# A change to a kernel

A Trainium2 kernel in raw Bass. Each change is traced through the code before it is run; then its result is given, and at the end why.

## The inputs

From the reference program:

~~~python
kernel_name = 'mk_conv_seq_d2_conv_nchw512_0d2925'
_drawn_inputs = setup_inputs
def setup_inputs(seed: int = 0):
    np.random.seed(seed)
    _w = jnp.asarray
    def _rec_inputs():
        import jax
        import jax.numpy as jnp
        _gk = jax.random.key(seed)
        x = 7.22e-05 + 1 * jax.random.normal(jax.random.fold_in(_gk, 1), (4, 512, 64, 64), jnp.float32)
        return x
    x = _rec_inputs()
    def _L0_conv_setup():
        import jax, jax.numpy as jnp
        import numpy as np
        B, C, H, W = (4, 512, 64, 64)
        CI = C // 4
        key = jax.random.key(seed)
        ks = jax.random.split(key, 9)
        s = 1.0 / np.sqrt(C)
        si = 1.0 / np.sqrt(CI)
        return {'x': jax.random.normal(ks[0], (B, C, H, W), dtype=jnp.float32), 'wq': jax.random.uniform(ks[1], (CI, C), jnp.float32, -s, s), 'bq': jax.random.uniform(ks[2], (CI,), jnp.float32, -s, s), 'wk': jax.random.uniform(ks[3], (CI, C), jnp.float32, -s, s), 'bk': jax.random.uniform(ks[4], (CI,), jnp.float32, -s, s), 'wv': jax.random.uniform(ks[5], (CI, C), jnp.float32, -s, s), 'bv': jax.random.uniform(ks[6], (CI,), jnp.float32, -s, s), 'wo': jax.random.uniform(ks[7], (C, CI), jnp.float32, -si, si), 'bo': jax.random.uniform(ks[8], (C,), jnp.float32, -si, si)}
    _L0_conv_all = _L0_conv_setup()
    _L0_conv_in = {k: v for k, v in _L0_conv_all.items() if k in ('wq', 'bq', 'wk', 'bk', 'wv', 'bv', 'wo', 'bo', )}
    del _L0_conv_all
    def _L1_conv_setup():
        import jax, jax.numpy as jnp
        import numpy as np
        CB = 4
        CD = 128
        key = jax.random.key(seed)
        kx, kw = jax.random.split(key)
        x = jax.random.normal(kx, (8, 512, 128, 128), dtype=jnp.float32)
        wc = jax.random.normal(kw, (CB, CD, CD), dtype=jnp.float32) * 0.02
        return {'x': x, 'wc': wc}
    _L1_conv_all = _L1_conv_setup()
    _L1_conv_in = {k: v for k, v in _L1_conv_all.items() if k in ('wc', )}
    del _L1_conv_all
    return {
        "x": x,
        "L0_conv_wq": _L0_conv_in["wq"],
        "L0_conv_bq": _L0_conv_in["bq"],
        "L0_conv_wk": _L0_conv_in["wk"],
        "L0_conv_bk": _L0_conv_in["bk"],
        "L0_conv_wv": _L0_conv_in["wv"],
        "L0_conv_bv": _L0_conv_in["bv"],
        "L0_conv_wo": _L0_conv_in["wo"],
        "L0_conv_bo": _L0_conv_in["bo"],
        "L1_conv_wc": _L1_conv_in["wc"],
    }
def setup_inputs(seed=0):
    import zlib
    import numpy as np
    out = dict(_drawn_inputs(seed))
    spreads = {}
    factors = {'L0_conv_bq': 4.046, 'L0_conv_bk': 8.0, 'L0_conv_bv': 3.607}
    for name, (base, spread) in spreads.items():
        noise = np.random.default_rng([zlib.crc32(name.encode()), seed]).standard_normal(out[name].shape)
        drawn = base * np.exp(spread * noise) if base else spread * noise
        out[name] = jnp.asarray(drawn.astype(out[name].dtype))
    for name, factor in factors.items():
        out[name] = (out[name] * factor).astype(out[name].dtype)
    return out
~~~

## The kernel

This version passes the check below. Parts that the changes do not touch are left out, as marked.

~~~python
import concourse.bass as bass
from concourse import mybir
from contextlib import ExitStack
def attention_conv_kernel(nc: bass.Bass, x: bass.AP, wq: bass.AP, bq: bass.AP, wk: bass.AP,
                          bk: bass.AP, wv: bass.AP, bv: bass.AP, wo: bass.AP, bo: bass.AP,
                          wc: bass.AP, out: bass.AP):
    fp32 = mybir.dt.float32
    fp32r = mybir.dt.float32r
    ALU = mybir.AluOpType
    ACT = mybir.ActivationFunctionType
    AX = mybir.AxisListType
    B, C, H, W = x.shape
    N = H * W
    P = 128
    CT = C // P
    QC = 512
    CHUNKS = N // QC
    PAIRS = N // P // 2
    PT = QC // P
    G = B * CHUNKS
    LAST = PAIRS - 1
    SPLIT = 3
    TILES = SPLIT * CHUNKS
    START = CT
    assert wq.shape[0] == P and wc.shape[1] == P and PAIRS == 2 * CHUNKS and B >= 3 and CT == PT == 4
    x_v = x.rearrange("b (c p) h w -> p b c (h w)", p=P)
    out_v = out.rearrange("b (c p) h w -> p b c (h w)", p=P)
    q_dram = [nc.dram_tensor(f"q_{part}_scratch", [G, P, QC], fp32, kind="Internal").ap()
              for part in ("hi", "lo")]
    k_dram = [nc.dram_tensor(f"k_{part}_scratch", [G, P, QC], fp32, kind="Internal").ap()
              for part in ("hi", "lo")]
    v_dram = [nc.dram_tensor(f"v_{part}_scratch", [G, P, SPLIT * P], fp32, kind="Internal").ap()
              for part in ("hi", "lo")]
    vn_dram = nc.dram_tensor("v_nat_scratch", [G, P, P], fp32, kind="Internal").ap()
    ctx = ExitStack()
    with ctx:
        def sb(name, shape, dt=fp32):
            return ctx.enter_context(nc.sbuf_tensor(name, shape, dt))
        def sem(name):
            return ctx.enter_context(nc.semaphore(name))
# ... lines 41 to 52 left out
        ones = sb("ones", [P, 1])
        s_sb = sb("s_sb", [P, PAIRS, 2, QC])
# ... lines 55 to 59 left out
        xs_lo = sb("xs_lo", [P, CT, QC], fp32r)
        k_hi = sb("k_hi", [P, N], fp32r)
        k_lo = sb("k_lo", [P, N], fp32r)
        v_nat = sb("v_nat", [P, CHUNKS, P])
        v_hi = sb("v_hi", [P, SPLIT * CHUNKS, P], fp32r)
        v_lo = sb("v_lo", [P, SPLIT * CHUNKS, P], fp32r)
        q_hi = sb("q_hi", [P, QC], fp32r)
        q_lo = sb("q_lo", [P, QC], fp32r)
        stage_hi = sb("stage_hi", [P, QC], fp32r)
        stage_lo = sb("stage_lo", [P, QC], fp32r)
        stage_nat = sb("stage_nat", [P, P])
        even_hi = sb("even_hi", [P, 2, QC], fp32r)
        even_lo = sb("even_lo", [P, 2, QC], fp32r)
        odd_hi = sb("odd_hi", [P, QC], fp32r)
        odd_lo = sb("odd_lo", [P, QC], fp32r)
        odd_nat = sb("odd_nat", [P, QC])
        max_sb = sb("max_sb", [P, 2, QC])
        max_col = sb("max_col", [P, PT])
        max_all = sb("max_all", [P, QC])
        sum_sb = sb("sum_sb", [P, 2, QC])
        nat_sum = sb("nat_sum", [P, QC])
        warm = sb("warm", [P, 1])
        rsum_col = sb("rsum_col", [P, PT])
        rsum_all = sb("rsum_all", [P, QC])
        a_sb = sb("a_sb", [P, QC])
        a_hi = sb("a_hi", [P, QC], fp32r)
        a_lo = sb("a_lo", [P, QC], fp32r)
        def bank(name, shape):
            return ctx.enter_context(nc.psum_tensor(name, shape, fp32))
        s_ps = bank("s_ps", [P, 2, 2, QC])
        p_ps = bank("p_ps", [P, 2, QC])
        pv_ps = bank("pv_ps", [P, QC])
        w_ps = bank("w_ps", [P, QC])
# ... lines 93 to 114 left out
        v_loaded = [sem(f"v_loaded{t}") for t in range(CHUNKS)]
        q_spilled = sem("q_spilled")
        k_spilled = sem("k_spilled")
        v_spilled = sem("v_spilled")
# ... lines 119 to 125 left out
        q_hi_done = sem("q_hi_done")
        q_lo_done = sem("q_lo_done")
        v_hi_done = sem("v_hi_done")
        v_nat_done = sem("v_nat_done")
        v_lo_done = sem("v_lo_done")
        s_ready = sem("s_ready")
        s_saved = sem("s_saved")
# ... lines 133 to 138 left out
        first_sub_done = sem("first_sub_done")
        sub_done = sem("sub_done")
        exps_done = sem("exps_done")
        expn_done = sem("expn_done")
        p_lo_done = sem("p_lo_done")
        sums_done = sem("sums_done")
        natsum_done = sem("natsum_done")
        half_total = sem("half_total")
        pv_done = sem("pv_done")
        total_done = sem("total_done")
        sumc_ready = sem("sumc_ready")
# ... lines 150 to 152 left out
        a_done = sem("a_done")
        a_hi_done = sem("a_hi_done")
        a_lo_done = sem("a_lo_done")
        y_ready = sem("y_ready")
        y_saved = sem("y_saved")
        SETUP_STEPS = 3 + CT + 1
        LOADS2 = 2 + CT
        V_AT = 2
        V_OUT_AT = 6
        K_AT = {7: (0,), 8: (1, 2), 9: (3,)}
        K_OUT_AT = 10
        Q_AT = {11: (0,), 12: (1, 2), 13: (3,)}
        Q_OUT_AT = 14
        Y_LOAD_AT = 10
        A_AT = 3
        XS_AT = 5
        NAT_LAG = 3
        def tiles(p):
            i = SPLIT * (p // 2)
            return [(i + 2, 0)] if p % 2 else [(i, 0), (i + 1, 1)]
        block = ctx.enter_context(nc.Block())
        @block.sync
        def _(sp):
            def x_part(n, c):
                return x_v[:, n // CHUNKS, c, (n % CHUNKS) * QC:(n % CHUNKS + 1) * QC]
# ... lines 178 to 184 left out
            def spill_k(n):
                sp.wait_ge(k_lo_done, n + 1)
                sp.dma_start(k_dram[0][n], stage_hi[:, :].bitcast(fp32)).then_inc(k_spilled, 16)
                sp.dma_start(k_dram[1][n], stage_lo[:, :].bitcast(fp32)).then_inc(k_spilled, 16)
            def spill_v(n):
                sp.wait_ge(v_lo_done, n + 1)
                sp.dma_start(v_dram[0][n], stage_hi[:, 0:SPLIT * P].bitcast(fp32)).then_inc(v_spilled, 16)
                sp.dma_start(v_dram[1][n], stage_lo[:, 0:SPLIT * P].bitcast(fp32)).then_inc(v_spilled, 16)
                sp.dma_start(vn_dram[n], stage_nat[:, :]).then_inc(v_spilled, 16)
            def load_q(m):
                sp.wait_ge(q_spilled, 32 * m)
                sp.wait_ge(s_ready, PAIRS * m)
                sp.dma_start(q_hi[:, :].bitcast(fp32), q_dram[0][m]).then_inc(q_loaded, 16)
                sp.dma_start(q_lo[:, :].bitcast(fp32), q_dram[1][m]).then_inc(q_loaded, 16)
            def reload_k(n):
                t = n % CHUNKS
                sp.wait_ge(s_ready, PAIRS * (n - t - 1) + 2 * t + 2)
                sp.wait_ge(k_spilled, 32 * (n - CHUNKS + 1))
                sp.dma_start(k_hi[:, t * QC:(t + 1) * QC].bitcast(fp32), k_dram[0][n]).then_inc(k_loaded[t], 16)
                sp.dma_start(k_lo[:, t * QC:(t + 1) * QC].bitcast(fp32), k_dram[1][n]).then_inc(k_loaded[t], 16)
            def reload_v(n):
                t = n % CHUNKS
                sp.wait_ge(pv_done, PAIRS * (n - t - 1) + 2 * t + 2)
                sp.wait_ge(v_spilled, 48 * (n - CHUNKS + 1))
                part = slice(SPLIT * t, SPLIT * (t + 1))
                sp.dma_start(v_hi[:, part, :].rearrange("p a c -> p (a c)").bitcast(fp32), v_dram[0][n])\
                  .then_inc(v_loaded[t], 16)
                sp.dma_start(v_lo[:, part, :].rearrange("p a c -> p (a c)").bitcast(fp32), v_dram[1][n])\
                  .then_inc(v_loaded[t], 16)
                sp.dma_start(v_nat[:, t, :], vn_dram[n]).then_inc(v_loaded[t], 16)
            def load_xk(g):
                n = g + CHUNKS
                for c in range(CT):
                    if g >= 2:
                        sp.wait_ge(y_stored[c], 16 * (g - 1))
                    elif g == 1:
                        sp.wait_ge(vx_ready, n)
                        sp.wait_ge(xs_lo_done, CT * (n - 1) + c + 1)
                    sp.dma_start(x_raw[:, c, :], x_part(n, c)).then_inc(xk_loaded[c], 16)
# ... lines 224 to 236 left out
            def period(g):
                t = g % CHUNKS
                project = g < G - CHUNKS
                more = g < G - CHUNKS
                n = g + CHUNKS
                if project:
                    load_xk(g)
                for p in range(PAIRS):
                    if g and p == Y_LOAD_AT:
                        load_xy(g - 1, project)
                    if project and p == V_OUT_AT:
                        spill_v(n)
                    if project and p == K_OUT_AT:
                        spill_k(n)
                    if project and p == Q_OUT_AT:
                        spill_q(n)
                    if more and p % 2 and p < LAST and t == CHUNKS - 2:
                        reload_k(g + 2 + p // 2)
                    if more and p == K_OUT_AT and t == CHUNKS - 1:
                        reload_k(g + CHUNKS)
                    if more and p % 2 == 0 and p and t == CHUNKS - 1:
                        reload_v(g + p // 2)
                if g == G - 1:
                    sp.wait_ge(expn_done, CHUNKS * g + 1)
                    sp.dma_start(x_last, x_v[:, g // CHUNKS, :, t * QC:(t + 1) * QC])\
                      .then_inc(x_last_loaded, 16)
                if g:
                    store(g - 1, 0, x_raw)
                if g + 2 < G:
                    load_q(g + 2)
                if g:
                    for c in range(1, CT):
                        store(g - 1, c, x_raw)
                if more and t == CHUNKS - 1:
                    reload_v(g + CHUNKS)
# ... lines 272 to 298 left out
        def _(pe):
# ... lines 300 to 327 left out
            def split_product(o, a_lo, a_hi, b_lo, b_hi, start, stop):
                pe.matmul(o, a_lo, b_hi, start=start, stop=False)
                pe.matmul(o, a_hi, b_lo, start=False, stop=False)
                return pe.matmul(o, a_hi, b_hi, start=False, stop=stop)
# ... lines 332 to 347 left out
            def scores(p, m):
                for h in range(2):
                    keys = slice((2 * p + h) * P, (2 * p + h + 1) * P)
                    mm = split_product(s_ps[:, p % 2, h, :], k_lo[:, keys], k_hi[:, keys],
                                       q_lo[:, :], q_hi[:, :], start=True, stop=True)
                mm.then_inc(s_ready, 1)
            def values(p, g):
                for i, h in tiles(p):
                    lo, hi = (odd_lo[:, :], odd_hi[:, :]) if p % 2 else (even_lo[:, h, :], even_hi[:, h, :])
                    pe.wait_ge(p_lo_done, TILES * g + i + 1)
                    mm = split_product(pv_ps[:, :], v_lo[:, i, :], v_hi[:, i, :], lo, hi,
                                       start=(i == 0), stop=False)
                if p % 2:
                    pe.wait_ge(expn_done, CHUNKS * g + p // 2 + 1)
                    mm = pe.matmul(pv_ps[:, :], v_nat[:, p // 2, :], odd_nat[:, :], start=False,
                                   stop=(p == LAST))
                mm.then_inc(pv_done, 1)
            def layer2(c, m, of, to):
                pe.matmul(to, M_sb[:, c, :], of[:, c, :], start=True, stop=False)
                split_product(to, woM_lo[:, c, :], woM_hi[:, c, :], a_lo[:, :], a_hi[:, :],
                              start=False, stop=True).then_inc(y_ready, 1)
            def max_transpose(m):
                pe.wait_ge(max_folded, m + 1)
# ... lines 371 to 381 left out
            def sum_columns(g):
                pe.wait_ge(total_done, g + 1)
                for k in range(PT):
                    mm = pe.matmul(sumc_ps[:, k:k + 1], sum_sb[:, 0, k * P:(k + 1) * P], ones[:, :],
                                   start=True, stop=True)
                mm.then_inc(sumc_ready, 1)
            def sum_broadcast(g):
                pe.wait_ge(rcol_done, g + 1)
                broadcast_column(sumb_ps, rsum_col).then_inc(sumb_ready, 1)
            def period(g, first=False, ahead=True, project=True, new_k=None, new_v=None):
                n = g + CHUNKS
                y = not first
                for p in range(PAIRS):
# ... lines 395 to 402 left out
                    if ahead:
# ... lines 404 to 409 left out
                        if p >= 2:
                            pe.wait_ge(max_done, PAIRS * (g + 1) + p - 1)
                        if new_k is not None and p % 2 == 0:
                            pe.wait_ge(k_loaded[p // 2], 32 * new_k)
                        scores(p, g + 1)
                    if 0 < p and (p < LAST or not ahead):
                        if p == 1 and y:
                            pe.wait_ge(a_done, g)
                        if new_v is not None and p % 2:
                            pe.wait_ge(v_loaded[p // 2], 48 * new_v)
                        values(p - 1, g)
                    if project and V_AT <= p < V_AT + PT:
                        if p == V_AT:
# ... lines 423 to 453 left out
                sum_columns(g)
                if ahead:
                    if new_v is not None:
                        pe.wait_ge(v_loaded[CHUNKS - 1], 48 * new_v)
                    values(LAST - 1, g)
                sum_broadcast(g)
                if ahead:
                    values(LAST, g)
# ... lines 462 to 511 left out
        def _(act):
            act.sem_inc(y_saved, START)
            def split_x(c, of):
                act.activation(xs_hi[:, c, :], of[:, c, :], ACT.Copy).then_inc(xs_hi_done, 1)
            def keys(n, to):
                act.wait_ge(kx_ready, n + 1)
                act.activation(to, w_ps[:, :], ACT.Identity, bias=bk_c[:, :]).then_inc(k_hi_done, 1)
            def queries(n, of, to):
                act.wait_ge(xs_used, CT * (n + 1))
                act.activation(to, of, ACT.Identity, bias=bq_c[:, :]).then_inc(q_hi_done, 1)
            def new_values(n, of, to, to_nat):
                act.wait_ge(vx_ready, n + 1)
                act.activation(to, of[:, 0:SPLIT * P], ACT.Copy).then_inc(v_hi_done, 1)
                act.activation(to_nat, of[:, SPLIT * P:QC], ACT.Copy).then_inc(v_nat_done, 1)
            def save(p, m):
                act.wait_ge(s_ready, PAIRS * m + p + 1)
                act.activation(s_sb[:, p, :, :], s_ps[:, p % 2, :, :], ACT.Copy).then_inc(s_saved, 1)
            def exp_hi(p, g, first):
                if p == 0:
                    act.wait_ge(first_sub_done, g + 1)
                if not first or p >= 2:
                    act.wait_ge(pv_done, PAIRS * g + p - 1)
                if p == 0:
                    act.activation(even_hi[:, 0, :], s_sb[:, 0, 0, :], ACT.Exp)
                    if not first:
                        sum_copy(g - 1)
                act.wait_ge(sub_done, PAIRS * g + p + 1)
                if p == 0:
                    act.activation(even_hi[:, 1, :], s_sb[:, 0, 1, :], ACT.Exp)
                elif p % 2 == 0:
                    act.activation(even_hi[:, :, :], s_sb[:, p, :, :], ACT.Exp)
                else:
                    act.activation(odd_hi[:, :], s_sb[:, p, 0, :], ACT.Exp)
            def exp_whole(p, g, first):
                for i, h in tiles(p):
                    if not first or i >= 2:
                        act.wait_ge(sums_done, TILES * g + i - 1)
                    elif i == 0:
                        act.wait_ge(v_lo_done, CHUNKS)
                        act.wait_ge(q_lo_done, CHUNKS)
                    act.activation(p_ps[:, i % 2, :], s_sb[:, p, h, :], ACT.Exp).then_inc(exps_done, 1)
                if p % 2:
                    if not first or p > 1:
                        act.wait_ge(natsum_done, CHUNKS * g + p // 2)
                    act.activation(odd_nat[:, :], s_sb[:, p, 1, :], ACT.Exp).then_inc(expn_done, 1)
            def layer2(c, m, to, of):
                act.wait_ge(y_ready, CT * m + c + 1)
                act.activation(to[:, c, :], of, ACT.Gelu, bias=y_bias[:, c:c + 1]).then_inc(y_saved, 1)
            def max_copy(m):
                act.wait_ge(maxb_ready, m + 1)
                act.activation(max_all[:, :], maxb_ps, ACT.Copy).then_inc(maxb_saved, 1)
            def sum_copy(g):
                act.wait_ge(sumb_ready, g + 1)
                act.activation(rsum_all[:, :], sumb_ps, ACT.Copy).then_inc(rsum_saved, 1)
            def split_a(g):
                act.wait_ge(a_done, g + 1)
                act.activation(a_hi[:, :], a_sb[:, :], ACT.Copy).then_inc(a_hi_done, 1)
            def period(g, first=False, ahead=True, project=True):
                n = g + CHUNKS
                y = not first
                exp_hi(0, g, first)
                for p in range(PAIRS):
                    exp_whole(p, g, first)
                    if p == LAST:
                        break
                    if ahead:
                        act.wait_ge(exps_done, TILES * g + tiles(p)[-1][0] + 1)
                        if p % 2:
                            act.wait_ge(expn_done, CHUNKS * g + p // 2 + 1)
                        save(p, g + 1)
                    exp_hi(p + 1, g, first)
                    if p == 0 and y:
                        split_a(g - 1)
                    if project and V_AT <= p < V_AT + CT:
                        c = p - V_AT
                        act.wait_ge(xk_loaded[c], 16 * (g + 1))
                        split_x(c, x_raw)
                    if project and p == V_OUT_AT:
                        act.wait_ge(q_spilled, 32 * (n - 1))
                        if y:
                            act.wait_ge(v_spilled, 48 * g)
                        new_values(n, w_ps, stage_hi[:, 0:SPLIT * P], stage_nat[:, :])
                    if project and p == K_OUT_AT:
                        act.wait_ge(v_spilled, 48 * (g + 1))
                        keys(n, stage_hi[:, :])
                    if project and p == Q_OUT_AT:
                        act.wait_ge(k_spilled, 32 * (g + 1))
                        queries(n, w_ps[:, :], stage_hi[:, :])
                if ahead:
                    act.wait_ge(exps_done, TILES * (g + 1))
                    act.wait_ge(expn_done, CHUNKS * (g + 1))
                    save(LAST, g + 1)
                if y:
                    for c in range(CT):
                        layer2(c, g - 1, x_raw, y_ps[c])
                if ahead:
                    max_copy(g + 1)
                    act.activation(warm[:, :], ones[:, :], ACT.Exp)
            act.wait_ge(b_loaded, 16 * 3)
            for n in range(CHUNKS):
# ... lines 612 to 624 left out
                    act.wait_ge(x0_loaded[n + 1], 16)
                    for c in range(CT):
                        split_x(c, s_sb[:, 2 * n + 2:2 * n + 4, :, :].rearrange("p a b n -> p (a b) n"))
                new_values(n, p_ps[:, 1, :], v_hi[:, SPLIT * n:SPLIT * (n + 1), :]
                           .rearrange("p a c -> p (a c)"), v_nat[:, n, :])
                if n:
                    save(2 * n - 2, 0)
                    save(2 * n - 1, 0)
# ... lines 633 to 648 left out
        def _(pool):
            pool.memset(ones[:, :], 1.0).then_inc(consts_ready, 1)
            pool.memset(ident[:, :], 0.0).then_inc(ident_zero, 1)
            pool.wait_ge(ident_zero, 1)
            pool.affine_select(out=ident[:, :], in_=ident[:, :], compare_op=ALU.not_equal, fill=1.0,
                               base=0, pattern=[[-1, P]], channel_multiplier=1).then_inc(consts_ready, 1)
            def split_x(c, n, of):
                pool.wait_ge(xs_hi_done, CT * n + c + 1)
                pool.tensor_tensor(xs_lo[:, c, :], of[:, c, :], xs_hi[:, c, :].bitcast(fp32),
                                   ALU.subtract).then_inc(xs_lo_done, 1)
            def split_a(g):
                pool.wait_ge(a_hi_done, g + 1)
                pool.tensor_tensor(a_lo[:, :], a_sb[:, :], a_hi[:, :].bitcast(fp32),
                                   ALU.subtract).then_inc(a_lo_done, 1)
            def native_sum(p, g):
                k = p // 2
                pool.wait_ge(expn_done, CHUNKS * g + k + 1)
                if k == 0:
                    pool.tensor_tensor(nat_sum[:, :], odd_nat[:, :], ones[:, :].broadcast_to([P, QC]), ALU.mult)\
                        .then_inc(natsum_done, 1)
                else:
                    pool.wait_ge(natsum_done, CHUNKS * g + k)
                    pool.tensor_tensor(nat_sum[:, :], odd_nat[:, :], nat_sum[:, :], ALU.add)\
                        .then_inc(natsum_done, 1)
            def period(g, first=False, project=True):
                n = g + CHUNKS
                pool.wait_ge(maxb_saved, g + 1)
                for p in range(PAIRS):
                    if p == 0:
                        for h, done in ((0, first_sub_done), (1, sub_done)):
                            pool.tensor_tensor(s_sb[:, 0, h, :], s_sb[:, 0, h, :], max_all[:, :],
                                               ALU.subtract).then_inc(done, 1)
                    else:
                        pool.tensor_tensor(s_sb[:, p, :, :], s_sb[:, p, :, :],
                                           max_all[:, None, :].broadcast_to([P, 2, QC]), ALU.subtract)\
                            .then_inc(sub_done, 1)
                    if p == A_AT and not first:
                        split_a(g - 1)
                    if project and XS_AT <= p < XS_AT + CT:
                        split_x(p - XS_AT, n, x_raw)
                    if p > NAT_LAG and (p - NAT_LAG) % 2:
                        if p - NAT_LAG == 1 and not first:
                            pool.wait_ge(total_done, g)
                        native_sum(p - NAT_LAG, g)
                native_sum(LAST - 2, g)
                native_sum(LAST, g)
            for n in range(CHUNKS):
                for c in range(CT):
                    split_x(c, n, s_sb[:, 2 * n:2 * n + 2, :, :].rearrange("p a b n -> p (a b) n"))
            period(0, first=True)
            with pool.Fori(1, G - CHUNKS) as g:
                period(g)
            with pool.Fori(G - CHUNKS, G) as g:
                period(g, project=False)
            split_a(G - 1)
        @block.vector
        def _(dve):
# ... lines 706 to 718 left out
            def second_weights(t):
                if t == 0:
                    dve.wait_ge(w2_loaded, 16 * LOADS2)
                    for i in range(CT):
                        add = dve.tensor_tensor(M_sb[:, i, :], M_sb[:, i, :], ident[:, :], ALU.add)
                    add.then_inc(m_ready, 1)
                if t > CT:
                    return
                dve.wait_ge(setup_ps, 4 + t)
                if t == CT:
                    dve.tensor_copy(y_bias[:, :], pv_ps[:, 0:CT]).then_inc(setup_saved, 1)
                    return
                dve.tensor_copy(woM_hi[:, t, :], pv_ps[:, 0:P]).then_inc(setup_hi, 1)
                dve.wait_ge(setup_hi, 3 + t)
                dve.tensor_tensor(woM_lo[:, t, :], pv_ps[:, 0:P], woM_hi[:, t, :].bitcast(fp32),
                                  ALU.subtract).then_inc(setup_saved, 1)
            def keys(n, hi, lo):
                dve.wait_ge(k_hi_done, n + 1)
                dve.scalar_tensor_tensor(out=lo, in0=w_ps[:, :], scalar=bk_c[:, :], in1=hi.bitcast(fp32),
                                         op0=ALU.add, op1=ALU.subtract).then_inc(k_lo_done, 1)
            def queries(n, of, hi, lo):
                dve.wait_ge(q_hi_done, n + 1)
                dve.scalar_tensor_tensor(out=lo, in0=of, scalar=bq_c[:, :], in1=hi.bitcast(fp32),
                                         op0=ALU.add, op1=ALU.subtract).then_inc(q_lo_done, 1)
            def new_values(n, of, hi, lo):
                dve.wait_ge(v_hi_done, n + 1)
                dve.wait_ge(v_nat_done, n + 1)
                dve.tensor_tensor(lo, of[:, 0:SPLIT * P], hi.bitcast(fp32), ALU.subtract)\
                   .then_inc(v_lo_done, 1)
            def running_max(p, m):
                dve.wait_ge(s_saved, PAIRS * m + p + 1)
                if p == 0:
                    dve.tensor_copy(max_sb[:, :, :], s_ps[:, 0, :, :]).then_inc(max_done, 1)
                else:
                    dve.wait_ge(max_done, PAIRS * m + p)
                    dve.tensor_tensor(max_sb[:, :, :], s_ps[:, p % 2, :, :], max_sb[:, :, :], ALU.max)\
                       .then_inc(max_done, 1)
            def fold_max(m):
                dve.wait_ge(max_done, PAIRS * (m + 1))
                dve.tensor_tensor(max_sb[:, 0, :], max_sb[:, 0, :], max_sb[:, 1, :], ALU.max)\
                   .then_inc(max_folded, 1)
            def max_columns(m):
                dve.wait_ge(maxt_ready, m + 1)
                dve.tensor_reduce(max_col[:, :], maxt_ps, AX.X, ALU.max).then_inc(maxcol_done, 1)
            def rest_of_split(p, i, h, g):
                lo, hi = (odd_lo[:, :], odd_hi[:, :]) if p % 2 else (even_lo[:, h, :], even_hi[:, h, :])
                dve.wait_ge(exps_done, TILES * g + i + 1)
                dve.tensor_tensor(lo, p_ps[:, i % 2, :], hi.bitcast(fp32), ALU.subtract)\
                   .then_inc(p_lo_done, 1)
            def running_sum(i, g):
                if i < 2:
                    dve.tensor_copy(sum_sb[:, i, :], p_ps[:, i, :]).then_inc(sums_done, 1)
                else:
                    dve.wait_ge(sums_done, TILES * g + i - 1)
                    dve.tensor_tensor(sum_sb[:, i % 2, :], p_ps[:, i % 2, :], sum_sb[:, i % 2, :],
                                      ALU.add).then_inc(sums_done, 1)
            def split_total(g):
                dve.wait_ge(sums_done, TILES * (g + 1))
                dve.tensor_tensor(sum_sb[:, 0, :], sum_sb[:, 0, :], sum_sb[:, 1, :], ALU.add)\
                   .then_inc(half_total, 1)
            def total(g):
                dve.wait_ge(half_total, g + 1)
                dve.wait_ge(natsum_done, CHUNKS * (g + 1))
                dve.tensor_tensor(sum_sb[:, 0, :], sum_sb[:, 0, :], nat_sum[:, :], ALU.add)\
                   .then_inc(total_done, 1)
            def reciprocal(g):
                dve.wait_ge(sumc_ready, g + 1)
                dve.reciprocal(rsum_col[:, :], sumc_ps).then_inc(rcol_done, 1)
            def normalise(g, first):
                dve.wait_ge(rsum_saved, g + 1)
                dve.wait_ge(pv_done, PAIRS * (g + 1))
                if not first:
                    dve.wait_ge(a_lo_done, g)
                dve.tensor_tensor(a_sb[:, :], pv_ps[:, :], rsum_all[:, :], ALU.mult).then_inc(a_done, 1)
            def period(g, first=False, ahead=True, project=True):
                n = g + CHUNKS
                for p in range(PAIRS):
                    if p and ahead:
                        running_max(p - 1, g + 1)
                    for i, h in tiles(p):
                        rest_of_split(p, i, h, g)
                        running_sum(i, g)
                    if project and p == V_OUT_AT:
                        new_values(n, w_ps, stage_hi[:, 0:SPLIT * P], stage_lo[:, 0:SPLIT * P])
                    if project and p == K_OUT_AT:
                        keys(n, stage_hi[:, :], stage_lo[:, :])
                    if project and p == Q_OUT_AT:
                        queries(n, w_ps[:, :], stage_hi[:, :], stage_lo[:, :])
                if ahead:
                    running_max(LAST, g + 1)
                    fold_max(g + 1)
                split_total(g)
                total(g)
                if ahead:
                    max_columns(g + 1)
                reciprocal(g)
                normalise(g, first)
            for n in range(CHUNKS):
                keys(n, k_hi[:, n * QC:(n + 1) * QC], k_lo[:, n * QC:(n + 1) * QC])
                if n == 0:
                    queries(0, p_ps[:, 0, :], q_hi[:, :], q_lo[:, :])
                elif n < CHUNKS - 1:
                    queries(n, p_ps[:, 0, :], stage_hi[:, :], stage_lo[:, :])
                part = slice(SPLIT * n, SPLIT * (n + 1))
                new_values(n, p_ps[:, 1, :], v_hi[:, part, :].rearrange("p a c -> p (a c)"),
                           v_lo[:, part, :].rearrange("p a c -> p (a c)"))
                second_weights(n)
# ... lines 826 to 839 left out
_INS = ["x", "L0_conv_wq", "L0_conv_bq", "L0_conv_wk", "L0_conv_bk", "L0_conv_wv", "L0_conv_bv",
        "L0_conv_wo", "L0_conv_bo", "L1_conv_wc"]
def kernel(**inputs):
# ... lines 843 to 848 left out
    for name in _INS:
        a = _np.ascontiguousarray(inputs[name])
        arrays[f"in_{name}_dram"] = a
        args.append(nc.dram_tensor(f"in_{name}_dram", a.shape, _mybir.dt.from_np(a.dtype),
                                   kind="ExternalInput").ap())
    shape = tuple(inputs["x"].shape)
    out = nc.dram_tensor("out_dram", shape, _mybir.dt.float32, kind="ExternalOutput").ap()
# ... lines 856 to 859 left out
~~~

## The check

Each version is built for the chip and then run in the instruction-level simulator with its race detector on. The run must end, and the outputs must be finite and agree with the reference within bounds. A version can fail by a data race, a semaphore race, a deadlock, NaN or inf, wrong values, a read of memory that it has not written, or a refusal by the build. The simulator fills memory that was never written with NaN and refuses most reads of bytes that still belong to an earlier tile.

## Change 1, to the kernel above

~~~diff
--- before.py
+++ after.py
@@ -19,8 +19,8 @@
     PT = QC // P
     G = B * CHUNKS
     LAST = PAIRS - 1
-    SPLIT = 3
-    TILES = SPLIT * CHUNKS
+    TILES = 2 * PAIRS
+    RING = 3
     START = CT
     assert wq.shape[0] == P and wc.shape[1] == P and PAIRS == 2 * CHUNKS and B >= 3 and CT == PT == 4
     x_v = x.rearrange("b (c p) h w -> p b c (h w)", p=P)
@@ -29,9 +29,8 @@
               for part in ("hi", "lo")]
     k_dram = [nc.dram_tensor(f"k_{part}_scratch", [G, P, QC], fp32, kind="Internal").ap()
               for part in ("hi", "lo")]
-    v_dram = [nc.dram_tensor(f"v_{part}_scratch", [G, P, SPLIT * P], fp32, kind="Internal").ap()
+    v_dram = [nc.dram_tensor(f"v_{part}_scratch", [G, P, QC], fp32, kind="Internal").ap()
               for part in ("hi", "lo")]
-    vn_dram = nc.dram_tensor("v_nat_scratch", [G, P, P], fp32, kind="Internal").ap()
     ctx = ExitStack()
     with ctx:
         def sb(name, shape, dt=fp32):
@@ -60,28 +59,21 @@
         xs_lo = sb("xs_lo", [P, CT, QC], fp32r)
         k_hi = sb("k_hi", [P, N], fp32r)
         k_lo = sb("k_lo", [P, N], fp32r)
-        v_nat = sb("v_nat", [P, CHUNKS, P])
-        v_hi = sb("v_hi", [P, SPLIT * CHUNKS, P], fp32r)
-        v_lo = sb("v_lo", [P, SPLIT * CHUNKS, P], fp32r)
+        v_hi = sb("v_hi", [P, TILES, P], fp32r)
+        v_lo = sb("v_lo", [P, TILES, P], fp32r)
         q_hi = sb("q_hi", [P, QC], fp32r)
         q_lo = sb("q_lo", [P, QC], fp32r)
         stage_hi = sb("stage_hi", [P, QC], fp32r)
         stage_lo = sb("stage_lo", [P, QC], fp32r)
-        stage_nat = sb("stage_nat", [P, P])
-        even_hi = sb("even_hi", [P, 2, QC], fp32r)
-        even_lo = sb("even_lo", [P, 2, QC], fp32r)
-        odd_hi = sb("odd_hi", [P, QC], fp32r)
-        odd_lo = sb("odd_lo", [P, QC], fp32r)
-        odd_nat = sb("odd_nat", [P, QC])
+        p_hi = sb("p_hi", [P, 2, 2, QC], fp32r)
+        p_lo = sb("p_lo", [P, RING, QC], fp32r)
         max_sb = sb("max_sb", [P, 2, QC])
         max_col = sb("max_col", [P, PT])
         max_all = sb("max_all", [P, QC])
         sum_sb = sb("sum_sb", [P, 2, QC])
-        nat_sum = sb("nat_sum", [P, QC])
         warm = sb("warm", [P, 1])
         rsum_col = sb("rsum_col", [P, PT])
         rsum_all = sb("rsum_all", [P, QC])
-        a_sb = sb("a_sb", [P, QC])
         a_hi = sb("a_hi", [P, QC], fp32r)
         a_lo = sb("a_lo", [P, QC], fp32r)
         def bank(name, shape):
@@ -126,7 +118,6 @@
         q_hi_done = sem("q_hi_done")
         q_lo_done = sem("q_lo_done")
         v_hi_done = sem("v_hi_done")
-        v_nat_done = sem("v_nat_done")
         v_lo_done = sem("v_lo_done")
         s_ready = sem("s_ready")
         s_saved = sem("s_saved")
@@ -139,11 +130,8 @@
         first_sub_done = sem("first_sub_done")
         sub_done = sem("sub_done")
         exps_done = sem("exps_done")
-        expn_done = sem("expn_done")
         p_lo_done = sem("p_lo_done")
         sums_done = sem("sums_done")
-        natsum_done = sem("natsum_done")
-        half_total = sem("half_total")
         pv_done = sem("pv_done")
         total_done = sem("total_done")
         sumc_ready = sem("sumc_ready")
@@ -166,10 +154,6 @@
         Y_LOAD_AT = 10
         A_AT = 3
         XS_AT = 5
-        NAT_LAG = 3
-        def tiles(p):
-            i = SPLIT * (p // 2)
-            return [(i + 2, 0)] if p % 2 else [(i, 0), (i + 1, 1)]
         block = ctx.enter_context(nc.Block())
         @block.sync
         def _(sp):
@@ -188,9 +172,8 @@
                 sp.dma_start(k_dram[1][n], stage_lo[:, :].bitcast(fp32)).then_inc(k_spilled, 16)
             def spill_v(n):
                 sp.wait_ge(v_lo_done, n + 1)
-                sp.dma_start(v_dram[0][n], stage_hi[:, 0:SPLIT * P].bitcast(fp32)).then_inc(v_spilled, 16)
-                sp.dma_start(v_dram[1][n], stage_lo[:, 0:SPLIT * P].bitcast(fp32)).then_inc(v_spilled, 16)
-                sp.dma_start(vn_dram[n], stage_nat[:, :]).then_inc(v_spilled, 16)
+                sp.dma_start(v_dram[0][n], stage_hi[:, :].bitcast(fp32)).then_inc(v_spilled, 16)
+                sp.dma_start(v_dram[1][n], stage_lo[:, :].bitcast(fp32)).then_inc(v_spilled, 16)
             def load_q(m):
                 sp.wait_ge(q_spilled, 32 * m)
                 sp.wait_ge(s_ready, PAIRS * m)
@@ -204,14 +187,13 @@
                 sp.dma_start(k_lo[:, t * QC:(t + 1) * QC].bitcast(fp32), k_dram[1][n]).then_inc(k_loaded[t], 16)
             def reload_v(n):
                 t = n % CHUNKS
-                sp.wait_ge(pv_done, PAIRS * (n - t - 1) + 2 * t + 2)
-                sp.wait_ge(v_spilled, 48 * (n - CHUNKS + 1))
-                part = slice(SPLIT * t, SPLIT * (t + 1))
+                sp.wait_ge(pv_done, TILES * (n - t - 1) + 4 * t + 4)
+                sp.wait_ge(v_spilled, 32 * (n - CHUNKS + 1))
+                part = slice(PT * t, PT * (t + 1))
                 sp.dma_start(v_hi[:, part, :].rearrange("p a c -> p (a c)").bitcast(fp32), v_dram[0][n])\
                   .then_inc(v_loaded[t], 16)
                 sp.dma_start(v_lo[:, part, :].rearrange("p a c -> p (a c)").bitcast(fp32), v_dram[1][n])\
                   .then_inc(v_loaded[t], 16)
-                sp.dma_start(v_nat[:, t, :], vn_dram[n]).then_inc(v_loaded[t], 16)
             def load_xk(g):
                 n = g + CHUNKS
                 for c in range(CT):
@@ -257,7 +239,7 @@
                     if more and p % 2 == 0 and p and t == CHUNKS - 1:
                         reload_v(g + p // 2)
                 if g == G - 1:
-                    sp.wait_ge(expn_done, CHUNKS * g + 1)
+                    sp.wait_ge(exps_done, TILES * g + 4)
                     sp.dma_start(x_last, x_v[:, g // CHUNKS, :, t * QC:(t + 1) * QC])\
                       .then_inc(x_last_loaded, 16)
                 if g:
@@ -352,16 +334,12 @@
                                        q_lo[:, :], q_hi[:, :], start=True, stop=True)
                 mm.then_inc(s_ready, 1)
             def values(p, g):
-                for i, h in tiles(p):
-                    lo, hi = (odd_lo[:, :], odd_hi[:, :]) if p % 2 else (even_lo[:, h, :], even_hi[:, h, :])
+                for h in range(2):
+                    i = 2 * p + h
                     pe.wait_ge(p_lo_done, TILES * g + i + 1)
-                    mm = split_product(pv_ps[:, :], v_lo[:, i, :], v_hi[:, i, :], lo, hi,
-                                       start=(i == 0), stop=False)
-                if p % 2:
-                    pe.wait_ge(expn_done, CHUNKS * g + p // 2 + 1)
-                    mm = pe.matmul(pv_ps[:, :], v_nat[:, p // 2, :], odd_nat[:, :], start=False,
-                                   stop=(p == LAST))
-                mm.then_inc(pv_done, 1)
+                    split_product(pv_ps[:, :], v_lo[:, i, :], v_hi[:, i, :], p_lo[:, i % RING, :],
+                                  p_hi[:, p % 2, h, :], start=(i == 0), stop=(i == TILES - 1))\
+                        .then_inc(pv_done, 1)
             def layer2(c, m, of, to):
                 pe.matmul(to, M_sb[:, c, :], of[:, c, :], start=True, stop=False)
                 split_product(to, woM_lo[:, c, :], woM_hi[:, c, :], a_lo[:, :], a_hi[:, :],
@@ -412,11 +390,11 @@
                         if new_k is not None and p % 2 == 0:
                             pe.wait_ge(k_loaded[p // 2], 32 * new_k)
                         scores(p, g + 1)
-                    if 0 < p and (p < LAST or not ahead):
+                    if p:
                         if p == 1 and y:
                             pe.wait_ge(a_done, g)
-                        if new_v is not None and p % 2:
-                            pe.wait_ge(v_loaded[p // 2], 48 * new_v)
+                        if new_v is not None and (p % 2 or p == LAST):
+                            pe.wait_ge(v_loaded[p // 2], 32 * new_v)
                         values(p - 1, g)
                     if project and V_AT <= p < V_AT + PT:
                         if p == V_AT:
@@ -454,8 +432,7 @@
                 sum_columns(g)
                 if ahead:
                     if new_v is not None:
-                        pe.wait_ge(v_loaded[CHUNKS - 1], 48 * new_v)
-                    values(LAST - 1, g)
+                        pe.wait_ge(v_loaded[CHUNKS - 1], 32 * new_v)
                 sum_broadcast(g)
                 if ahead:
                     values(LAST, g)
@@ -519,10 +496,9 @@
             def queries(n, of, to):
                 act.wait_ge(xs_used, CT * (n + 1))
                 act.activation(to, of, ACT.Identity, bias=bq_c[:, :]).then_inc(q_hi_done, 1)
-            def new_values(n, of, to, to_nat):
+            def new_values(n, of, to):
                 act.wait_ge(vx_ready, n + 1)
-                act.activation(to, of[:, 0:SPLIT * P], ACT.Copy).then_inc(v_hi_done, 1)
-                act.activation(to_nat, of[:, SPLIT * P:QC], ACT.Copy).then_inc(v_nat_done, 1)
+                act.activation(to, of, ACT.Copy).then_inc(v_hi_done, 1)
             def save(p, m):
                 act.wait_ge(s_ready, PAIRS * m + p + 1)
                 act.activation(s_sb[:, p, :, :], s_ps[:, p % 2, :, :], ACT.Copy).then_inc(s_saved, 1)
@@ -530,30 +506,25 @@
                 if p == 0:
                     act.wait_ge(first_sub_done, g + 1)
                 if not first or p >= 2:
-                    act.wait_ge(pv_done, PAIRS * g + p - 1)
+                    act.wait_ge(pv_done, TILES * g + 2 * p - 2)
                 if p == 0:
-                    act.activation(even_hi[:, 0, :], s_sb[:, 0, 0, :], ACT.Exp)
+                    act.activation(p_hi[:, 0, 0, :], s_sb[:, 0, 0, :], ACT.Exp)
                     if not first:
                         sum_copy(g - 1)
                 act.wait_ge(sub_done, PAIRS * g + p + 1)
                 if p == 0:
-                    act.activation(even_hi[:, 1, :], s_sb[:, 0, 1, :], ACT.Exp)
-                elif p % 2 == 0:
-                    act.activation(even_hi[:, :, :], s_sb[:, p, :, :], ACT.Exp)
+                    act.activation(p_hi[:, 0, 1, :], s_sb[:, 0, 1, :], ACT.Exp)
                 else:
-                    act.activation(odd_hi[:, :], s_sb[:, p, 0, :], ACT.Exp)
+                    act.activation(p_hi[:, p % 2, :, :], s_sb[:, p, :, :], ACT.Exp)
             def exp_whole(p, g, first):
-                for i, h in tiles(p):
-                    if not first or i >= 2:
+                for h in range(2):
+                    i = 2 * p + h
+                    if not first or p:
                         act.wait_ge(sums_done, TILES * g + i - 1)
                     elif i == 0:
                         act.wait_ge(v_lo_done, CHUNKS)
                         act.wait_ge(q_lo_done, CHUNKS)
-                    act.activation(p_ps[:, i % 2, :], s_sb[:, p, h, :], ACT.Exp).then_inc(exps_done, 1)
-                if p % 2:
-                    if not first or p > 1:
-                        act.wait_ge(natsum_done, CHUNKS * g + p // 2)
-                    act.activation(odd_nat[:, :], s_sb[:, p, 1, :], ACT.Exp).then_inc(expn_done, 1)
+                    act.activation(p_ps[:, h, :], s_sb[:, p, h, :], ACT.Exp).then_inc(exps_done, 1)
             def layer2(c, m, to, of):
                 act.wait_ge(y_ready, CT * m + c + 1)
                 act.activation(to[:, c, :], of, ACT.Gelu, bias=y_bias[:, c:c + 1]).then_inc(y_saved, 1)
@@ -565,7 +536,7 @@
                 act.activation(rsum_all[:, :], sumb_ps, ACT.Copy).then_inc(rsum_saved, 1)
             def split_a(g):
                 act.wait_ge(a_done, g + 1)
-                act.activation(a_hi[:, :], a_sb[:, :], ACT.Copy).then_inc(a_hi_done, 1)
+                act.activation(a_hi[:, :], rsum_all[:, :], ACT.Copy).then_inc(a_hi_done, 1)
             def period(g, first=False, ahead=True, project=True):
                 n = g + CHUNKS
                 y = not first
@@ -575,9 +546,7 @@
                     if p == LAST:
                         break
                     if ahead:
-                        act.wait_ge(exps_done, TILES * g + tiles(p)[-1][0] + 1)
-                        if p % 2:
-                            act.wait_ge(expn_done, CHUNKS * g + p // 2 + 1)
+                        act.wait_ge(exps_done, TILES * g + 2 * p + 2)
                         save(p, g + 1)
                     exp_hi(p + 1, g, first)
                     if p == 0 and y:
@@ -589,17 +558,16 @@
                     if project and p == V_OUT_AT:
                         act.wait_ge(q_spilled, 32 * (n - 1))
                         if y:
-                            act.wait_ge(v_spilled, 48 * g)
-                        new_values(n, w_ps, stage_hi[:, 0:SPLIT * P], stage_nat[:, :])
+                            act.wait_ge(v_spilled, 32 * g)
+                        new_values(n, w_ps[:, :], stage_hi[:, :])
                     if project and p == K_OUT_AT:
-                        act.wait_ge(v_spilled, 48 * (g + 1))
+                        act.wait_ge(v_spilled, 32 * (g + 1))
                         keys(n, stage_hi[:, :])
                     if project and p == Q_OUT_AT:
                         act.wait_ge(k_spilled, 32 * (g + 1))
                         queries(n, w_ps[:, :], stage_hi[:, :])
                 if ahead:
                     act.wait_ge(exps_done, TILES * (g + 1))
-                    act.wait_ge(expn_done, CHUNKS * (g + 1))
                     save(LAST, g + 1)
                 if y:
                     for c in range(CT):
@@ -625,8 +593,8 @@
                     act.wait_ge(x0_loaded[n + 1], 16)
                     for c in range(CT):
                         split_x(c, s_sb[:, 2 * n + 2:2 * n + 4, :, :].rearrange("p a b n -> p (a b) n"))
-                new_values(n, p_ps[:, 1, :], v_hi[:, SPLIT * n:SPLIT * (n + 1), :]
-                           .rearrange("p a c -> p (a c)"), v_nat[:, n, :])
+                new_values(n, p_ps[:, 1, :], v_hi[:, PT * n:PT * (n + 1), :]
+                           .rearrange("p a c -> p (a c)"))
                 if n:
                     save(2 * n - 2, 0)
                     save(2 * n - 1, 0)
@@ -658,18 +626,8 @@
                                    ALU.subtract).then_inc(xs_lo_done, 1)
             def split_a(g):
                 pool.wait_ge(a_hi_done, g + 1)
-                pool.tensor_tensor(a_lo[:, :], a_sb[:, :], a_hi[:, :].bitcast(fp32),
+                pool.tensor_tensor(a_lo[:, :], rsum_all[:, :], a_hi[:, :].bitcast(fp32),
                                    ALU.subtract).then_inc(a_lo_done, 1)
-            def native_sum(p, g):
-                k = p // 2
-                pool.wait_ge(expn_done, CHUNKS * g + k + 1)
-                if k == 0:
-                    pool.tensor_tensor(nat_sum[:, :], odd_nat[:, :], ones[:, :].broadcast_to([P, QC]), ALU.mult)\
-                        .then_inc(natsum_done, 1)
-                else:
-                    pool.wait_ge(natsum_done, CHUNKS * g + k)
-                    pool.tensor_tensor(nat_sum[:, :], odd_nat[:, :], nat_sum[:, :], ALU.add)\
-                        .then_inc(natsum_done, 1)
             def period(g, first=False, project=True):
                 n = g + CHUNKS
                 pool.wait_ge(maxb_saved, g + 1)
@@ -686,12 +644,6 @@
                         split_a(g - 1)
                     if project and XS_AT <= p < XS_AT + CT:
                         split_x(p - XS_AT, n, x_raw)
-                    if p > NAT_LAG and (p - NAT_LAG) % 2:
-                        if p - NAT_LAG == 1 and not first:
-                            pool.wait_ge(total_done, g)
-                        native_sum(p - NAT_LAG, g)
-                native_sum(LAST - 2, g)
-                native_sum(LAST, g)
             for n in range(CHUNKS):
                 for c in range(CT):
                     split_x(c, n, s_sb[:, 2 * n:2 * n + 2, :, :].rearrange("p a b n -> p (a b) n"))
@@ -742,8 +694,7 @@
                                          op0=ALU.add, op1=ALU.subtract).then_inc(q_lo_done, 1)
             def new_values(n, of, hi, lo):
                 dve.wait_ge(v_hi_done, n + 1)
-                dve.wait_ge(v_nat_done, n + 1)
-                dve.tensor_tensor(lo, of[:, 0:SPLIT * P], hi.bitcast(fp32), ALU.subtract)\
+                dve.tensor_tensor(lo, of, hi.bitcast(fp32), ALU.subtract)\
                    .then_inc(v_lo_done, 1)
             def running_max(p, m):
                 dve.wait_ge(s_saved, PAIRS * m + p + 1)
@@ -760,11 +711,13 @@
             def max_columns(m):
                 dve.wait_ge(maxt_ready, m + 1)
                 dve.tensor_reduce(max_col[:, :], maxt_ps, AX.X, ALU.max).then_inc(maxcol_done, 1)
-            def rest_of_split(p, i, h, g):
-                lo, hi = (odd_lo[:, :], odd_hi[:, :]) if p % 2 else (even_lo[:, h, :], even_hi[:, h, :])
+            def rest_of_split(p, h, g, first):
+                i = 2 * p + h
                 dve.wait_ge(exps_done, TILES * g + i + 1)
-                dve.tensor_tensor(lo, p_ps[:, i % 2, :], hi.bitcast(fp32), ALU.subtract)\
-                   .then_inc(p_lo_done, 1)
+                if not first or i >= RING:
+                    dve.wait_ge(pv_done, TILES * g + i - RING + 1)
+                dve.tensor_tensor(p_lo[:, i % RING, :], p_ps[:, h, :], p_hi[:, p % 2, h, :].bitcast(fp32),
+                                  ALU.subtract).then_inc(p_lo_done, 1)
             def running_sum(i, g):
                 if i < 2:
                     dve.tensor_copy(sum_sb[:, i, :], p_ps[:, i, :]).then_inc(sums_done, 1)
@@ -772,34 +725,29 @@
                     dve.wait_ge(sums_done, TILES * g + i - 1)
                     dve.tensor_tensor(sum_sb[:, i % 2, :], p_ps[:, i % 2, :], sum_sb[:, i % 2, :],
                                       ALU.add).then_inc(sums_done, 1)
-            def split_total(g):
+            def total(g):
                 dve.wait_ge(sums_done, TILES * (g + 1))
                 dve.tensor_tensor(sum_sb[:, 0, :], sum_sb[:, 0, :], sum_sb[:, 1, :], ALU.add)\
-                   .then_inc(half_total, 1)
-            def total(g):
-                dve.wait_ge(half_total, g + 1)
-                dve.wait_ge(natsum_done, CHUNKS * (g + 1))
-                dve.tensor_tensor(sum_sb[:, 0, :], sum_sb[:, 0, :], nat_sum[:, :], ALU.add)\
                    .then_inc(total_done, 1)
             def reciprocal(g):
                 dve.wait_ge(sumc_ready, g + 1)
                 dve.reciprocal(rsum_col[:, :], sumc_ps).then_inc(rcol_done, 1)
             def normalise(g, first):
                 dve.wait_ge(rsum_saved, g + 1)
-                dve.wait_ge(pv_done, PAIRS * (g + 1))
+                dve.wait_ge(pv_done, TILES * (g + 1))
                 if not first:
                     dve.wait_ge(a_lo_done, g)
-                dve.tensor_tensor(a_sb[:, :], pv_ps[:, :], rsum_all[:, :], ALU.mult).then_inc(a_done, 1)
+                dve.tensor_tensor(rsum_all[:, :], pv_ps[:, :], rsum_all[:, :], ALU.mult).then_inc(a_done, 1)
             def period(g, first=False, ahead=True, project=True):
                 n = g + CHUNKS
                 for p in range(PAIRS):
                     if p and ahead:
                         running_max(p - 1, g + 1)
-                    for i, h in tiles(p):
-                        rest_of_split(p, i, h, g)
-                        running_sum(i, g)
+                    for h in range(2):
+                        rest_of_split(p, h, g, first)
+                        running_sum(2 * p + h, g)
                     if project and p == V_OUT_AT:
-                        new_values(n, w_ps, stage_hi[:, 0:SPLIT * P], stage_lo[:, 0:SPLIT * P])
+                        new_values(n, w_ps[:, :], stage_hi[:, :], stage_lo[:, :])
                     if project and p == K_OUT_AT:
                         keys(n, stage_hi[:, :], stage_lo[:, :])
                     if project and p == Q_OUT_AT:
@@ -807,7 +755,6 @@
                 if ahead:
                     running_max(LAST, g + 1)
                     fold_max(g + 1)
-                split_total(g)
                 total(g)
                 if ahead:
                     max_columns(g + 1)
@@ -819,7 +766,7 @@
                     queries(0, p_ps[:, 0, :], q_hi[:, :], q_lo[:, :])
                 elif n < CHUNKS - 1:
                     queries(n, p_ps[:, 0, :], stage_hi[:, :], stage_lo[:, :])
-                part = slice(SPLIT * n, SPLIT * (n + 1))
+                part = slice(PT * n, PT * (n + 1))
                 new_values(n, p_ps[:, 1, :], v_hi[:, part, :].rearrange("p a c -> p (a c)"),
                            v_lo[:, part, :].rearrange("p a c -> p (a c)"))
                 second_weights(n)
~~~

### Trace

1. The hunks, in order.
   - Constants: `SPLIT` goes, `TILES = 2 * PAIRS` (24 to 32), and `RING = 3` is new. N = 4096, so CHUNKS = 8, PAIRS = 16, LAST = 15, G = 32.
   - DRAM: `v_dram` widens to QC and `vn_dram` goes.
   - SBUF: `v_hi`/`v_lo` hold 32 tiles. `p_hi` [P,2,2,QC] and `p_lo` [P,3,QC] replace the even/odd buffers. `v_nat`, `stage_nat`, `odd_nat`, `nat_sum` and `a_sb` go.
   - Semaphores: `v_nat_done`, `expn_done`, `natsum_done` and `half_total` go.
   - SP: `spill_v` and `reload_v` have two DMAs, `pv_done` counts tiles, and the `x_last` wait uses `exps_done`.
   - PE: `values` runs two split tiles per pair, and `values(LAST-1)` moves inside the loop.
   - ACT: exps go to `p_hi` and `p_ps[:, h]`; `split_a` reads `rsum_all`.
   - Pool: the native sums go; `split_a` reads `rsum_all`.
   - DVE: there is a ring wait, a single `total`, and `normalise` works in place on `rsum_all`.

2. Space per partition. Removed: v_nat 4096, stage_nat 512, even 8192, odd 4096, odd_nat 2048, nat_sum 2048, a_sb 2048, which is 23040 bytes. Added: v_hi/v_lo 8192, p_hi 8192, p_lo 6144, which is 22528. The total falls by 512 bytes. The PSUM banks are unchanged: s_ps 4, p_ps 2, pv_ps 1, w_ps 1.

3. V data. `act.activation(to, of, ACT.Copy)` writes all 512 columns of `stage_hi`, and DVE writes all of `stage_lo` after `v_hi_done`. `spill_v` waits `v_lo_done >= n + 1` and sends two DMAs, 32 per chunk. ACT waits `v_spilled` 32*g before it rewrites the stage and 32*(g+1) before `keys`; both match. In the prologue `v_hi[:, PT*n:PT*(n+1)]` covers tiles 0..31 over n = 0..7, so every tile is written.

4. `reload_v`. In period g with t = 7 and p = 2, n = g+1 and its t is 0, so the wait is `TILES * g + 4`. That is tiles 0..3 of period g, which are the readers of slice 0..3. At the end, n = g+8 has t = 7 and waits 32g+32. Each `v_loaded[t]` gains 32, which agrees with `32 * new_v`. PE at p = 15 runs pair 14, tiles 28 and 29, in chunk 7, and waits `v_loaded[7]` first. Can that wait, now earlier, deadlock? SP issues the reload at the end of the previous period, and it needs only that period's `pv_done`. No cycle arises.

5. `p_hi` reuse. `exp_hi(p+1)` writes slot (p+1)%2, last used by pair p-1. Its wait is `TILES * g + 2 * (p+1) - 2` = 32g+2p, meaning tiles 0..2p-1, so pair p-1 is complete. PE consumed it only after `p_lo_done`, so DVE's read is past as well. At p = 0 the wait is 32g-2, the previous pair 14, slot 0. At p = 1 it is 32g, pair 15, slot 1. In the first period slots 0 and 1 are fresh.

6. `p_lo` ring. Within a period, tile i waits for `TILES*g + i - 2`, so tile i-3 is done, which is right. Across periods 32 is not a multiple of 3: tile 30 sits in slot 0 and tile 31 in slot 1. Tile 0 of period g+1 takes slot 0 and waits only 32(g+1)-2, which leaves tile 30 uncovered; tile 1 waits 32(g+1)-1, which leaves tile 31 uncovered. Is this a race with PE? DVE runs `normalise(g, first)` before that, with `dve.wait_ge(pv_done, TILES * (g + 1))`. All 32 tiles are therefore complete before DVE starts the new period. The suspicion closes on that line.

7. `p_ps` and sums. Tile i writes bank h = i%2 after `sums_done >= 32g+i-1`, which counts tile i-2. DVE's subtraction precedes its `running_sum` in queue order, and VectorE is strict FIFO. In the first period i = 0 and 1 need no earlier sum, and i = 2 waits for 1. `total` waits 32(g+1) and writes `sum_sb[:, 0]`. The next `running_sum(0)` comes after `reciprocal`, which waits `sumc_ready`, so PE has read it.

8. Engine cycles, middle trip p = 8. PE `scores(8)` needs running_max(6), done at DVE's p = 7. DVE's tile 15 in that trip needs `pv_done` through tile 12, pair 6, issued at PE's p = 7. That needs `p_lo` of tiles 12 and 13 from DVE's p = 6. ACT `save(8)` needs `scores(8)`; `exp_hi(9)` needs pair 7, issued at PE's p = 8 right after those scores, and its exps were produced by ACT at p = 7. Every edge points backwards.
   - Last trip: DVE's tile 31 needs tile 28, issued in PE p = 15 after `scores(15)`. That needs running_max(13), DVE p = 14. Had pair 14 stayed behind `sum_columns`, `total` would need tile 31 and a cycle would form; the changed `if p:` avoids it.
   - The no-ahead path for pair 15 is in left-out lines, as are the max steps; the printed change does not alter pair 15's place.

9. `rsum_all` now carries both the reciprocal and the result. `sum_copy(g)` on ACT overwrites it in period g+1. Has `normalise(g-1)` written? ACT passed `act.wait_ge(a_done, g)` in `split_a(g-1)` in period g. ACT's own read raised `a_hi_done`, for which Pool's `split_a(g-1)` waits, so the `sub_done` wait below covers it. Has Pool's `split_a(g-1)`, at p = 3 of period g, finished reading? ACT waited through `sub_done` 16g+16 in period g, raised by Pool instructions issued later. The Trainium skill's GPSIMD Engine Reference says each core starts the next instruction only after its own share, and completion needs all eight cores; every core's read is therefore over once such a later increment arrives. `normalise` also waits `rsum_saved` before reading, and before its write waits `a_lo_done >= g`. In place, input and output are the same range, and only one input is in PSUM. `a_hi` and `a_lo` keep their earlier guards.

10. Removed Pool waits. Does `max_all` lose protection? `max_copy(g+1)` follows ACT's `sub_done` waits for all pairs of g. Pool's subtractions start after `maxb_saved >= g + 1`, raised after every `save`. `save(p, g+1)` waits `exps_done >= 32g+2p+2`, and `exp_hi(p)` is earlier on ACT. `xs_lo` is rewritten only after `xs_hi_done`, whose ACT write follows the earlier `queries` wait on `xs_used`.

11. `x_last` waits `exps_done >= 32g+4`. The old count stood for pair 1's final exp. Tiles 0..3 are all of pairs 0 and 1, with `exp_hi` of both earlier, so the new wait marks the same point. The alias itself is left out.

12. Arithmetic. Each tile contributes lo·hi, hi·lo and hi·hi, with `start` only at i = 0 and `stop` at 31. `a_done` guards the restart of `pv_ps`. The denominator sums all 32 tiles, 16 each in `sum_sb[:, 0]` and `[:, 1]`, so no keys are missed. The operands are fp32r throughout, as for the split tiles before.

13. Forecast: no fault was found in the printed lines. The riskiest new access is DVE's write of `p_lo` slots 0 and 1 at a period's start, where the ring wait is one tile short; `dve.wait_ge(pv_done, TILES * (g + 1))` in `normalise` closes it. The in-place `rsum_all` comes second and is closed by the `a_done` and `sub_done` waits. What stays open is whether left-out lines name a removed buffer or semaphore; no printed line shows one.

Verdict before the run: it passes the check (chance of passing: 88 in 100).

### Result

The version passed the check. It also gave the right result on a Trainium2 chip.

## Why change 1 passed

A near version deadlocked:

~~~text
DeadlockException: Deadlock detected!
simulate(): machine quiescent with 52 timeline(s) still parked — deadlock:
  core 0 I-128: parked on SemWait { wait: SyncWait { sync_type: semaphore, id: 160, ant_name: Some("v_lo_done"), wait_mode: sem_ge_imm, wait_value: Some(10), wait_reg: None }, receive_overhead_ns: 0 }
  core 0 I-2279: parked on SemWait { wait: SyncWait { sync_type: semaphore, id: 164, ant_name: Some("max_folded"), wait_mode: sem_ge_imm, wait_value: Some(2), wait_reg: None }, receive_overhead_ns: 29 }
[cut]
~~~

From that version to this one:

~~~diff
--- before.py
+++ after.py
@@ -391,8 +391,8 @@
                             pe.wait_ge(k_loaded[p // 2], 32 * new_k)
                         scores(p, g + 1)
-                    if 0 < p and (p < LAST or not ahead):
+                    if p:
                         if p == 1 and y:
                             pe.wait_ge(a_done, g)
-                        if new_v is not None and p % 2:
+                        if new_v is not None and (p % 2 or p == LAST):
                             pe.wait_ge(v_loaded[p // 2], 32 * new_v)
                         values(p - 1, g)
@@ -434,5 +434,4 @@
                     if new_v is not None:
                         pe.wait_ge(v_loaded[CHUNKS - 1], 32 * new_v)
-                    values(LAST - 1, g)
                 sum_broadcast(g)
                 if ahead:
@@ -533,8 +532,6 @@
                 act.wait_ge(maxb_ready, m + 1)
                 act.activation(max_all[:, :], maxb_ps, ACT.Copy).then_inc(maxb_saved, 1)
-            def sum_copy(g, first=False):
+            def sum_copy(g):
                 act.wait_ge(sumb_ready, g + 1)
-                if not first:
-                    act.wait_ge(a_lo_done, g)
                 act.activation(rsum_all[:, :], sumb_ps, ACT.Copy).then_inc(rsum_saved, 1)
             def split_a(g):
~~~

The tightest place is the tail of `period`. DVE's last tile, i = 31, waits `pv_done` for `TILES * g + i - RING + 1` = 32g + 29, so it needs tile 28, which belongs to pair 14. `if p:` makes PE issue `values(14, g)` at p = 15, before any PE wait that depends on tile 31.

The near version used `if 0 < p and (p < LAST or not ahead)` and put `values(LAST - 1, g)` behind `sum_columns(g)`. DVE then stops at tile 31, so `fold_max(g + 1)` and `total(g)`, which come later in its program, never run. PE likely stands in `max_transpose`, which waits `max_folded` for `m + 1`; the message's value 2 gives m = 1, hence g = 0. `sum_columns` would have blocked on `total_done` too. The `v_lo_done` wait for 10 fits SP in `spill_v(9)` of period 1, a consequence. The message names neither DVE nor `pv_done`. The rule comes from the code: a ring of three makes tile 31 depend on pair 14.

The across-period ring wait is short for tiles 30 and 31; `dve.wait_ge(pv_done, TILES * (g + 1))` in `normalise` covers it. The `a_lo_done` wait dropped from `sum_copy` took no part: ACT already waits for Pool subtractions issued after `split_a`.

The trace in hindsight. The forecast was right. Step 8 decided it: tile 31 needs tile 28, and pair 14 behind `sum_columns` would close a cycle. It named `total` as the blocked link; `fold_max` is blocked as well, and the message shows that one. Steps 6 and 9 close the ring's wrap and the in-place `rsum_all`. One clause is too narrow: step 4 says the reload needs only that period's `pv_done`, but `reload_v` also waits `v_spilled`. That count comes from `spill_v(n)`, which SP issued earlier in the same period, so the conclusion stands. The pass settles step 13's doubt whether left-out lines name a removed buffer or semaphore. Steps 8, 11 and 13 leaned on left-out lines: the no-ahead path and max steps, the alias of `x_last`, and the removed names; each said so.

To carry over. When a producer gains a wait on a short ring's consumer, compute the consumer tile its last write needs, and check that this tile is issued before every consumer-side wait that the producer satisfies only afterwards. Where the tile count is not a multiple of the ring, find the wait that covers the wrap between periods.
